# A change to a kernel

A Trainium2 kernel in Tile for eight cores. Each change is traced through the code before it is run; then its result is given, and at the end why.

## The inputs

From the reference program:

~~~python
kernel_name = 'mk_decoder_preln_d1_seqx_r4_d7a339'
~~~

The reference program's inputs, by name, type and shape, before any split over the cores:

~~~text
x: bfloat16 [8, 256, 512]
ctx_2048: bfloat16 [8, 256, 512]
L0_attn_q_w: bfloat16 [512, 512]
L0_attn_q_b: bfloat16 [512]
L0_attn_k_w: bfloat16 [512, 512]
L0_attn_k_b: bfloat16 [512]
L0_attn_v_w: bfloat16 [512, 512]
L0_attn_v_b: bfloat16 [512]
L0_attn_o_w: bfloat16 [512, 512]
L0_attn_o_b: bfloat16 [512]
L0_xattn_ssm_kernel: bfloat16 [32, 512]
L0_xattn_D: bfloat16 [32]
L0_ffn_gate_weight: bfloat16 [16, 512]
L0_ffn_expert_bias: bfloat16 [16]
L0_ffn_gate_proj: bfloat16 [16, 256, 512]
L0_ffn_up_proj: bfloat16 [16, 256, 512]
L0_ffn_down_proj: bfloat16 [16, 512, 256]
L0_ffn_shared_gate: bfloat16 [256, 512]
L0_ffn_shared_up: bfloat16 [256, 512]
L0_ffn_shared_down: bfloat16 [512, 256]
~~~

## The kernel

This version passes the check below.

~~~python
import concourse.bass as bass
import concourse.tile as tile
from concourse import mybir
from concourse.libnrt import ArmIdentity
from concourse.replica_groups import get_dma_mask_from_physical
from contextlib import ExitStack
BF = mybir.dt.bfloat16
FH = mybir.dt.float16
F32 = mybir.dt.float32
I32 = mybir.dt.int32
U32 = mybir.dt.uint32
ALU = mybir.AluOpType
ACT = mybir.ActivationFunctionType
AX = mybir.AxisListType
ENG = mybir.EngineType
NE = 16
H = 32
CS = 0.125
NUNC = 6
NREST = NE - NUNC
NPERS = 5
def pa_of(logical):
    return next(k for k in range(128) if ArmIdentity(k, n=128).logical == logical)
def input_shard_spec():
    b = (("core_a", "core_b", "hbm"), None, None)
    return {"x": b, "ctx_2048": b}
def kernel(tc, ins, outs):
    nc = tc.nc
    out = outs[0]
    x, ctx = ins["x"], ins["ctx_2048"]
    V, S, G, T = nc.vector, nc.scalar, nc.gpsimd, nc.tensor
    kpd = nc.dram_tensor("kp_scratch", [H, 640], FH)
    es = ExitStack()
    with es:
        cp = es.enter_context(tc.tile_pool(name="const", bufs=1))
        ps = es.enter_context(tc.tile_pool(name="ps", bufs=4, space=bass.MemoryType.PSUM))
        psy = es.enter_context(tc.tile_pool(name="psy", bufs=1, space=bass.MemoryType.PSUM))
        psa = es.enter_context(tc.tile_pool(name="psa", bufs=1, space=bass.MemoryType.PSUM))
        sm = es.enter_context(tc.tile_pool(name="small", bufs=2))
        fa = es.enter_context(tc.tile_pool(name="fa", bufs=3))
        tmp = ExitStack()
        bp = tmp.enter_context(tc.tile_pool(name="tmpb", bufs=1))
        bp2 = tmp.enter_context(tc.tile_pool(name="tmpb2", bufs=2))
        def ct(shape, name, dt=F32):
            return cp.tile(shape, dt, name=name)
        pid = nc.sync.partition_id()
        S.preload_act_table_set("natural_log_exp_and_others")
        es.enter_context(tc.manual_schedule(engines={ENG.PE, ENG.SP}))
        kraw = bp.tile([H, 512], BF, name="kraw")
        draw = ct([H, 1], "draw", BF)
        xn = bp.tile([128, 2, 512], BF, name="xn")
        cx = bp.tile([128, 2, 512], BF, name="cx")
        brow = bp.tile([128, 4, 512], BF, name="brow")
        ebias = ct([128, NE], "ebias", BF)
        bcol = ct([NE, 1], "bcol", BF)
        S.dma_start(out=kraw[:], in_=ins["L0_xattn_ssm_kernel"][:, :])
        nc.sync.dma_start(out=xn[:], in_=x[0].rearrange("(t p) d -> p t d", p=128))
        G.dma_start(out=draw[:], in_=ins["L0_xattn_D"][:].unsqueeze(1))
        wT = {}
        def load_w(nm):
            wT[nm] = bp.tile([128, 4, 512], BF, name="w" + nm)
            nc.sync.dma_start_transpose(out=wT[nm][:], in_=ins["L0_attn_%s_w" % nm][:, :])
        load_w("k")
        nc.sync.dma_start(out=cx[:], in_=ctx[0].rearrange("(t p) d -> p t d", p=128))
        load_w("q")
        load_w("v")
        kt = bp.tile([H, 640], FH, name="kt")
        V.memset(kt[:, 512:640], 0.0)
        V.tensor_copy(kt[:, 0:512], kraw[:, ::-1])
        V.tensor_tensor(out=kt[:, 511:512], in0=kraw[:, 0:1], in1=draw[:], op=ALU.add)
        S.dma_start(out=kpd[:, :], in_=kt[:])
        Tz = bp.tile([128, H, 512], FH, name="Tz")
        kd = kpd[:, :]
        for hh in range(4):
            src = bass.AP(kd.tensor, hh * 8 * 640, [[1, 128], [640, 8], [1, 512]])
            nc.sync.dma_start(out=Tz[:, hh * 8:hh * 8 + 8, :], in_=src)
            if hh == 1:
                load_w("o")
        gwT = ct([128, 4, NE], "gwT", BF)
        nc.sync.dma_start_transpose(out=gwT[:], in_=ins["L0_ffn_gate_weight"][:, :])
        idh, idb, id64 = ct([128, 128], "idh", FH), ct([128, 128], "idb", BF), ct([128, 128], "id64", FH)
        idf = ct([128, 128], "idf")
        def diag(t_, v_, b_, s_):
            G.memset(t_[:], 0.0)
            G.affine_select(out=t_[:], in_=t_[:], compare_op=ALU.not_equal, fill=v_, base=b_,
                            pattern=[[s_, 128]], channel_multiplier=1)
        epst = ct([128, 1], "epst")
        V.memset(epst[:], 1e-5)
        eps6 = ct([128, 1], "eps6")
        V.memset(eps6[:], 1e-6 / 256)
        warm = ct([128, 512], "warm", BF)
        V.memset(warm[:], 0.0)
        def keep_busy(n):
            for _ in range(n):
                pw = ps.tile([128, 512], F32, tag="a")
                T.matmul(pw[:], warm[:, 0:128], warm[:], start=True, stop=True)
        keep_busy(14)
        diag(idh, 1.0, 0, -1)
        V.memset(brow[:], 0.0)
        for n, nm in ((1, "k"), (0, "q"), (2, "v"), (3, "o")):
            G.dma_start(out=brow[0:1, n, :], in_=ins["L0_attn_%s_b" % nm][:].unsqueeze(0))
        diag(idb, 1.0, 0, -1)
        ones = bp.tile([128, 256], BF, name="ones")
        V.memset(ones[:], 0.0)
        V.memset(ones[0:1], 1.0)
        onec, oneb, onef = ct([128, 1], "onec", FH), ct([128, 1], "oneb", BF), ct([128, 1], "onef")
        V.memset(onef[:], 1.0)
        V.memset(onec[:], 1.0)
        V.memset(oneb[:], 1.0)
        bmask = bp.tile([128, 128], BF, name="bmask")
        V.memset(bmask[:], 0.0)
        for b in range(4):
            V.memset(bmask[32 * b:32 * b + 32, 32 * b:32 * b + 32], 1.0 / 256)
        def layernorm(src, dst, on_act):
            st = sm.tile([128, 6], F32, tag="st")
            mv = sm.tile([128, 2], F32, tag="mv")
            rs = sm.tile([128, 1], F32, tag="rs")
            V.bn_stats(out=st[:], in_=src)
            V.bn_aggr(out=mv[:], in_=st[:])
            S.activation(rs[:], mv[:, 1:2], ACT.Ln, bias=epst[:])
            S.activation(rs[:], rs[:], ACT.Exp, scale=-0.5)
            if on_act:
                nm = sm.tile([128, 1], F32, tag="nm")
                V.scalar_tensor_tensor(nm[:], mv[:, 0:1], -1.0, rs[:], op0=ALU.mult, op1=ALU.mult)
                S.activation(dst, src, ACT.Identity, bias=nm[:], scale=rs[:])
            else:
                V.tensor_scalar(dst, src, mv[:, 0:1], rs[:], op0=ALU.subtract, op1=ALU.mult)
        def transposed(src, dst, on_act):
            pt = ps.tile([128, 4, 128], FH, tag="a")
            for k in range(4):
                T.transpose(pt[:, k, :], src[:, k * 128:(k + 1) * 128], idh[:])
            if on_act:
                S.copy(dst, pt[:])
            else:
                V.tensor_copy(dst, pt[:])
        h1 = bp.tile([128, 2, 512], FH, name="h1")
        h1T = bp.tile([128, 4, 256], FH, name="h1T")
        for t in range(2):
            layernorm(xn[:, t, :], h1[:, t, :], False)
        for t in range(2):
            transposed(h1[:, t, :], h1T[:, :, t * 128:(t + 1) * 128], t == 1)
        X = [psa.tile([128, 512], F32, name="X%d" % t) for t in range(2)]
        qpT = bp.tile([128, 4, 256], FH, name="qpT")
        kp = bp.tile([128, 2, 512], FH, name="kp")
        vt = bp.tile([128, 2, 512], FH, name="vt")
        attnT = bp.tile([128, 4, 2, 8, 16], FH, name="attnT")
        def elu1(dst, pt, on_act):
            ex = bp2.tile([128, 512], F32, tag="ex")
            rl = bp2.tile([128, 512], F32, tag="rl")
            if on_act:
                S.activation(rl[:], pt[:], ACT.Relu, scale=-1.0)
                S.activation(ex[:], rl[:], ACT.Exp, scale=-1.0)
            else:
                V.tensor_scalar_min(rl[:], pt[:], 0.0)
                S.activation(ex[:], rl[:], ACT.Exp)
            V.scalar_tensor_tensor(dst, pt[:], 0.0, ex[:], op0=ALU.max, op1=ALU.add)
        def token_proj(nm, n, t):
            pt = ps.tile([128, 512], F32, tag="a")
            for k in range(4):
                T.matmul(pt[:], h1T[:, k, t * 128:(t + 1) * 128], wT[nm][:, k, :], start=(k == 0), stop=False)
            T.matmul(pt[:], ones[:, 0:128], brow[:, n, :], start=False, stop=True)
            return pt
        for t in range(2):
            elu1(kp[:, t, :], token_proj("k", 1, t), t == 1)
        cT = bp.tile([128, 4, H, 8], BF, name="cT")
        for k2 in range(2):
            pt = ps.tile([128, 2, 256], BF, tag="a")
            for kk in range(2):
                k = 2 * k2 + kk
                for t in range(2):
                    T.transpose(pt[:, kk, t * 128:(t + 1) * 128], cx[:, t, k * 128:(k + 1) * 128], idb[:])
            for kk in range(2):
                S.mul(cT[:, 3 - 2 * k2 - kk].rearrange("p h i -> p (h i)"), pt[:, kk], CS)
        for m2 in range(2):
            pt = ps.tile([128, 512], F32, tag="a")
            for mm in range(2):
                m = 2 * m2 + mm
                o = pt[:, mm * 256:(mm + 1) * 256]
                for k in range(4):
                    T.matmul(o, wT["q"][:, k, m * 128:(m + 1) * 128], h1T[:, k, :], start=(k == 0), stop=False)
                T.matmul(o, brow[:, 0, m * 128:(m + 1) * 128], ones[:, 0:256], start=False, stop=True)
            elu1(qpT[:, 2 * m2:2 * m2 + 2, :].rearrange("p a b -> p (a b)"), pt, m2 == 1)
        ks = psy.tile([128, 4], F32, tag="y")
        for g in range(4):
            for t in range(2):
                T.matmul(ks[:, g:g + 1], kp[:, t, g * 128:(g + 1) * 128], onec[:], start=(t == 0), stop=(t == 1))
        BD = bp.tile([128, 4, 128], FH, name="BD")
        ZB = bp.tile([128, 4, 128], FH, name="ZB")
        mb = bmask[:].unsqueeze(1).to_broadcast([128, 4, 128])
        V.tensor_tensor(out=ZB[:], in0=mb, in1=ks[:].unsqueeze(2).to_broadcast([128, 4, 128]), op=ALU.mult)
        for t in range(2):
            S.copy(vt[:, t, :], token_proj("v", 2, t)[:])
        kvp = bp.tile([128, H, 4, 36], FH, name="kvp")
        off, offs = 0, []
        for d in range(8):
            n = 8 - d
            offs.append(off)
            V.tensor_tensor(out=kvp[:, :, :, off:off + n].rearrange("p h k a -> p k h a"),
                            in0=cT[:, :, :, 0:n], in1=cT[:, :, :, d:8], op=ALU.mult)
            off += n
        recs = []
        for g2 in range(2):
            den = ps.tile([128, 512], F32, tag="a")
            for gg in range(2):
                g = 2 * g2 + gg
                T.matmul(den[:, gg * 256:(gg + 1) * 256], ZB[:, g, :], qpT[:, g, :], start=True, stop=True)
            rec = bp2.tile([128, 512], F32, tag="rec")
            S.activation(rec[:], den[:], ACT.Ln, bias=eps6[:])
            S.activation(rec[:], rec[:], ACT.Exp, scale=-1.0)
            recs.append(rec)
        kv = ps.tile([128, 4, 128], F32, tag="a")
        for g in range(4):
            for t in range(2):
                T.matmul(kv[:, g, :], kp[:, t, g * 128:(g + 1) * 128], vt[:, t, g * 128:(g + 1) * 128],
                         start=(t == 0), stop=(t == 1))
        V.tensor_tensor(out=BD[:], in0=kv[:], in1=mb, op=ALU.mult)
        perm = bp.tile([128, 128], BF, name="perm")
        G.tensor_copy(perm[:].rearrange("p (i h) -> p i h", i=8), idb[:].rearrange("p (h i) -> p i h", i=8))
        for t in range(2):
            T.matmul(X[t][:], perm[:], xn[:, t, :], start=True, stop=False, skip_group_check=True)
            T.matmul(X[t][:], ones[:, 0:128], brow[:, 3, :], start=False, stop=False, skip_group_check=True)
        diag(idf, 1.0, 0, -1)
        G.dma_start(out=bcol[:], in_=ins["L0_ffn_expert_bias"][:].unsqueeze(1))
        G.dma_start(out=ebias[:], in_=ins["L0_ffn_expert_bias"][:].partition_broadcast(128))
        iotb = ct([128, NE], "iotb", BF)
        G.iota(iotb[:], pattern=[[1, NE]], base=0, channel_multiplier=0, allow_small_or_imprecise_dtypes=True)
        tr16 = ct([NE, NE], "tr16")
        G.memset(tr16[:], 1.0)
        G.affine_select(out=tr16[:], in_=tr16[:], compare_op=ALU.is_gt, fill=0.0, base=0,
                        pattern=[[-1, NE]], channel_multiplier=1)
        iot = ct([NE, NE], "iot")
        G.iota(iot[:], pattern=[[1, NE]], base=0, channel_multiplier=0, allow_small_or_imprecise_dtypes=True)
        evec = ct([NE, 1], "evec")
        G.iota(evec[:], pattern=[[0, 1]], base=0, channel_multiplier=1, allow_small_or_imprecise_dtypes=True)
        tri = ct([128, 2, 4, 4], "tri")
        G.memset(tri[:], 1.0)
        G.affine_select(out=tri[:], in_=tri[:], compare_op=ALU.is_gt, fill=0.0, base=0,
                        pattern=[[0, 2], [1, 4], [-1, 4]], channel_multiplier=0)
        bcf = ct([NE, 1], "bcf")
        G.tensor_copy(bcf[:], bcol[:])
        r1, r2, rank, oh = ct([NE, NE], "r1"), ct([NE, NE], "r2"), ct([NE, 1], "rank"), ct([NE, NE], "oh")
        V.tensor_scalar(r1[:], ebias[0:NE], bcf[:], None, op0=ALU.is_gt)
        V.scalar_tensor_tensor(r2[:], ebias[0:NE], bcf[:], tr16[:], op0=ALU.is_equal, op1=ALU.mult)
        V.tensor_tensor(out=r1[:], in0=r1[:], in1=r2[:], op=ALU.add)
        V.tensor_reduce(out=rank[:], in_=r1[:], op=ALU.add, axis=AX.X)
        V.tensor_scalar(oh[:], iot[:], rank[:], None, op0=ALU.is_equal)
        before, later = ct([NE, NE], "before"), ct([NE, 1], "later")
        V.tensor_tensor(out=before[:], in0=r1[:], in1=idf[0:NE, 0:NE], op=ALU.add)
        V.tensor_scalar(before[:], before[:], -1.0, 1.0, op0=ALU.mult, op1=ALU.add)
        V.tensor_scalar(later[:], rank[:], NUNC - 0.5, None, op0=ALU.is_gt)
        selp = ct([128, NE, 128], "selp", BF)
        G.memset(selp[:], 0.0)
        G.tensor_copy(selp[0:NE, 0:NUNC], oh[:, 0:NUNC].unsqueeze(2).to_broadcast([NE, NUNC, 128]))
        po = psy.tile([1, NUNC], F32, tag="y")
        T.matmul(po[:], evec[:], oh[:, 0:NUNC], start=True, stop=True)
        ordi = ct([1, NUNC], "ordi", I32)
        V.tensor_copy(ordi[:], po[:])
        Y36 = bp.tile([128, 4, 36, H], FH, name="Y36")
        def conv(c):
            h0 = 8 * c
            for nh in (3, 3, 2):
                yt = ps.tile([128, 3, 4, 36], F32, tag="a")
                for hh in range(nh):
                    for d in range(3, -1, -1):
                        T.matmul(yt[:, hh, 0:d + 1, :], Tz[:, h0 + hh, d * 128:(d + 1) * 128],
                                 kvp[:, h0 + hh, 3 - d:4, :], start=(d == 3), stop=(d == 0), skip_group_check=True)
                S.copy(Y36[:, :, :, h0:h0 + nh].rearrange("p k a h -> p h k a"), yt[:, 0:nh])
                h0 += nh
        for g2 in range(2):
            num = ps.tile([128, 512], F32, tag="a")
            for gg in range(2):
                g = 2 * g2 + gg
                T.matmul(num[:, gg * 256:(gg + 1) * 256], BD[:, g, :], qpT[:, g, :], start=True, stop=True)
            V.tensor_tensor(out=attnT[:, 2 * g2:2 * g2 + 2].rearrange("p g t i h -> p (g t) h i"),
                            in0=num[:].rearrange("p (a h i) -> p a h i", a=4, i=8),
                            in1=recs[g2][:].rearrange("p (a h i) -> p a h i", a=4, i=8), op=ALU.mult)
        conv(0)
        for t in range(2):
            for g in range(4):
                T.matmul(X[t][:], attnT[:, g, t].rearrange("p i h -> p (i h)"), wT["o"][:, g, :],
                         start=False, stop=(g == 3), skip_group_check=True)
        diag(id64, 1.0 / (CS * CS), -127, 1)
        backb, backh = ct([128, 128], "backb", BF), ct([128, 128], "backh", FH)
        for b_ in (backb, backh):
            G.tensor_copy(b_[:].rearrange("p (h i) -> p i h", i=8), idb[:].rearrange("p (i h) -> p i h", i=8))
        q2 = bp.tile([128, 2, 512], FH, name="q2")
        qT = bp.tile([128, 4, 2, 8, 16], FH, name="qT")
        Pt = [bp.tile([128, 4, 8, 8, 16], FH, name="P%d" % t) for t in range(2)]
        h3 = ct([128, 2, 512], "h3", FH)
        hT = ct([128, 4, 256], "hT", FH)
        def query(t):
            layernorm(X[t][:], q2[:, t, ::-1], t == 1)
        def products(t, h0, h1_):
            pv = Pt[t][:].rearrange("p k i j h -> p k (i j) h")
            for d in range(8):
                n = 8 - d
                y = Y36[:, :, offs[d]:offs[d] + n, 16 * t + h0:16 * t + h1_]
                E = G if d in (0, 4) else V
                E.tensor_tensor(out=pv[:, :, d:d + 9 * (n - 1) + 1:9, h0:h1_], in0=qT[:, :, t, 0:n, h0:h1_], in1=y, op=ALU.mult)
                if d:
                    E.tensor_tensor(out=pv[:, :, 8 * d:8 * d + 9 * (n - 1) + 1:9, h0:h1_], in0=qT[:, :, t, d:8, h0:h1_],
                                    in1=y, op=ALU.mult)
        def gated(t):
            for k in range(4):
                for i in range(8):
                    T.matmul(X[t][:, (3 - k) * 128:(4 - k) * 128], Pt[t][:, k, i].rearrange("p j h -> p (j h)"), id64[:],
                             start=False, stop=(i == 7), skip_group_check=True)
        query(0)
        query(1)
        conv(1)
        transposed(q2[:, 0, :], qT[:, :, 0].rearrange("p k i h -> p k (i h)"), False)
        conv(2)
        transposed(q2[:, 1, :], qT[:, :, 1].rearrange("p k i h -> p k (i h)"), True)
        products(0, 0, 16)
        conv(3)
        products(1, 0, 8)
        gated(0)
        products(1, 8, 16)
        gated(1)
        xhi, xlo = ct([128, 2, 512], "xhi", BF), ct([128, 2, 512], "xlo", BF)
        for t in range(2):
            layernorm(X[t][:], h3[:, t, :], t == 0)
            S.copy(xhi[:, t], X[t][:])
            V.tensor_tensor(out=xlo[:, t], in0=X[t][:], in1=xhi[:, t], op=ALU.subtract)
        X1b = psa.tile([128, 256], F32, name="X1b")
        parts = (((X[0], 0, 512),), ((X[1], 0, 256), (X1b, 256, 512)))
        def restore(t):
            for x_, a, b in parts[t]:
                for i, part in enumerate((xhi, xlo)):
                    T.matmul(x_[:, 0:b - a], backb[:], part[:, t, a:b], start=(i == 0), stop=False, skip_group_check=True)
        def ordered(t, pool, tag):
            pt = pool.tile([128, 4, 128], F32, tag=tag, name="pt")
            for k in range(4):
                T.matmul(pt[:, k, :], h3[:, t, k * 128:(k + 1) * 128], backh[:], start=True, stop=True)
            S.copy(hT[:, :, t * 128:(t + 1) * 128], pt[:])
        tmp.close()
        fp = es.enter_context(tc.tile_pool(name="fw", bufs=1, reuse_waits="tile"))
        PROJ = ("gate", "up", "down")
        def slot_tiles(nm, pool):
            return (pool.tile([128, 4, 256], BF, name="wg" + nm), pool.tile([128, 4, 256], BF, name="wu" + nm),
                    pool.tile([128, 2, 512], BF, name="wd" + nm))
        def load_slot(s):
            for w_, n in zip(w[s], PROJ):
                nc.sync.dma_start_transpose(
                    out=w_[:], in_=ins["L0_ffn_%s_proj" % n][bass.ds(order[s], 1)].rearrange("e i h -> (e i) h"))
        w = {NE: slot_tiles("s", cp)}
        for s in range(NE):
            w[s] = slot_tiles("p%d" % s, cp if s < NPERS else fp)
        for w_, n in zip(w[NE], PROJ):
            nc.sync.dma_start_transpose(out=w_[:], in_=ins["L0_ffn_shared_" + n][:, :])
        _, order = nc.values_load_multi_w_load_instructions(
            ordi[:], engines=[ENG.SP], min_val=0, max_val=NE - 1,
            skip_runtime_bounds_check_because="a permutation of the experts by construction")
        for s in range(NUNC):
            load_slot(s)
        cwT = ct([128, 256], "cwT", BF)
        G.memset(cwT[:], 0.0)
        acts = fp.tile([128, NE + 1, 2, 256], BF, name="acts")
        def act_of(s):
            return acts[:, s]
        def proj(w_, p_, t0=0, t1=256):
            for c in range(2):
                for k in range(4):
                    T.matmul(p_[:, c, t0:t1], w_[:, k, c * 128:(c + 1) * 128], hT[:, k, t0:t1], start=(k == 0), stop=(k == 3))
        def weights(s):
            wbp = psy.tile([128, 256], F32, tag="y")
            T.matmul(wbp[:], selp[:, s, :], cwT[:], start=True, stop=True)
            return wbp[:].unsqueeze(1).to_broadcast([128, 2, 256])
        def late_act(s, pg, pu):
            sg = fa.tile([128, 2, 256], BF, tag="sg")
            us = fa.tile([128, 2, 256], BF, tag="us")
            S.activation(sg[:], pg[:], ACT.Silu)
            S.copy(us[:], pu[:])
            G.tensor_tensor(out=act_of(s), in0=us[:], in1=sg[:], op=ALU.mult)
        def gate_up(s, late=False):
            pg = ps.tile([128, 2, 256], F32, tag="a")
            pu = ps.tile([128, 2, 256], F32, tag="a")
            proj(w[s][0], pg)
            if late:
                proj(w[s][1], pu)
                late_act(s, pg, pu)
            else:
                sg = fa.tile([128, 2, 256], BF, tag="sg")
                S.activation(sg[:], pg[:], ACT.Silu)
                sw = fa.tile([128, 2, 256], BF, tag="sw")
                V.tensor_tensor(out=sw[:], in0=sg[:], in1=weights(s), op=ALU.mult)
                proj(w[s][1], pu)
                V.tensor_tensor(out=act_of(s), in0=pu[:], in1=sw[:], op=ALU.mult)
        def late_weights(s):
            V.tensor_tensor(out=act_of(s), in0=act_of(s), in1=weights(s), op=ALU.mult)
        def down(t, *slots_):
            for s in slots_:
                for c in range(2):
                    for x_, a, b in parts[t]:
                        T.matmul(x_[:, 0:b - a], act_of(s)[:, c, t * 128:(t + 1) * 128], w[s][2][:, c, a:b],
                                 start=False, stop=(c == 1), skip_group_check=True)
        def halves(s):
            return ps.tile([128, 2, 256], F32, tag="a", name="pg"), ps.tile([128, 2, 256], F32, tag="a", name="pu")
        ordered(0, ps, "a")
        pgs, pus = halves(NE)
        pg0, pu0 = halves(0)
        proj(w[NE][0], pgs, 0, 128)
        proj(w[NE][1], pus, 0, 128)
        proj(w[0][0], pg0, 0, 128)
        ordered(1, psy, "y")
        proj(w[0][1], pu0, 0, 128)
        lg = psy.tile([128, 2, NE], F32, tag="y")
        for t in range(2):
            for k in range(4):
                T.matmul(lg[:, t, :], hT[:, k, t * 128:(t + 1) * 128], gwT[:, k, :], start=(k == 0), stop=(k == 3))
        restore(0)
        restore(1)
        proj(w[NE][0], pgs, 128, 256)
        proj(w[NE][1], pus, 128, 256)
        late_act(NE, pgs, pus)
        proj(w[0][0], pg0, 128, 256)
        proj(w[0][1], pu0, 128, 256)
        late_act(0, pg0, pu0)
        pg1, pu1 = halves(1)
        proj(w[1][0], pg1)
        sc, bi = ct([128, 2, NE], "sc"), ct([128, 2, NE], "bi")
        S.activation(sc[:], lg[:], ACT.Exp, scale=-1.0)
        V.tensor_scalar_add(sc[:], sc[:], 1.0)
        V.reciprocal(sc[:], sc[:])
        V.tensor_tensor(out=bi[:], in0=sc[:], in1=ebias[:].unsqueeze(1).to_broadcast([128, 2, NE]), op=ALU.add)
        pr = ct([128, 2, 4, 6], "pr")
        b4 = bi[:].rearrange("p t (g e) -> p t g e", g=4)
        V.tensor_tensor(out=pr[:, :, :, 0:3], in0=b4[:, :, :, 0:3], in1=b4[:, :, :, 1:4], op=ALU.add)
        V.tensor_tensor(out=pr[:, :, :, 3:5], in0=b4[:, :, :, 0:2], in1=b4[:, :, :, 2:4], op=ALU.add)
        V.tensor_tensor(out=pr[:, :, :, 5:6], in0=b4[:, :, :, 0:1], in1=b4[:, :, :, 3:4], op=ALU.add)
        gs = ct([128, 2, 4], "gs")
        V.tensor_reduce(out=gs[:], in_=pr[:], op=ALU.max, axis=AX.X)
        ga = gs[:].unsqueeze(2).to_broadcast([128, 2, 4, 4])
        gb = gs[:].unsqueeze(3).to_broadcast([128, 2, 4, 4])
        cc2, c2 = ct([128, 2, 4, 2, 4], "cc2"), ct([128, 2, 4, 4], "c2")
        V.tensor_tensor(out=c2[:], in0=ga, in1=gb, op=ALU.is_equal)
        V.tensor_tensor(out=cc2[:, :, :, 0, :], in0=ga, in1=gb, op=ALU.is_gt)
        V.tensor_tensor(out=cc2[:, :, :, 1, :], in0=c2[:], in1=tri[:], op=ALU.mult)
        gr = ct([128, 2, 4], "gr")
        V.tensor_reduce(out=gr[:], in_=cc2[:], op=ALU.add, axis=AX.XY)
        V.tensor_scalar(gr[:], gr[:], 1.5, -1e30, op0=ALU.is_gt, op1=ALU.mult)
        mk = ct([128, 2, NE], "mk")
        V.tensor_tensor(out=mk[:].rearrange("p t (g e) -> p t g e", g=4), in0=b4,
                        in1=gr[:].unsqueeze(3).to_broadcast([128, 2, 4, 4]), op=ALU.add)
        m8, ix = ct([128, 2, 8], "m8"), ct([128, 2, 8], "ix", mybir.dt.uint32)
        for t in range(2):
            V.max(out=m8[:, t, :], in_=mk[:, t, :])
        for t in range(2):
            V.max_index(ix[:, t, :], m8[:, t, :], mk[:, t, :])
        eq4, rp = ct([128, 2, NE, 4], "eq4", BF), ct([128, 2, NE], "rp", BF)
        V.tensor_tensor(out=eq4[:], in0=iotb[:].unsqueeze(1).unsqueeze(3).to_broadcast([128, 2, NE, 4]),
                        in1=ix[:, :, 0:4].unsqueeze(2).to_broadcast([128, 2, NE, 4]), op=ALU.is_equal)
        with nc.allow_low_precision("sums of four zeros and ones"):
            V.tensor_reduce(out=rp[:], in_=eq4[:], op=ALU.add, axis=AX.X)
        acn = psy.tile([NE, 1], F32, tag="y")
        for t in range(2):
            T.matmul(acn[:], rp[:, t, :], oneb[:], start=(t == 0), stop=(t == 1))
        proj(w[1][1], pu1)
        late_act(1, pg1, pu1)
        act1, pos, oh2 = ct([NE, 1], "act1"), ct([NE, 1], "pos"), ct([NE, NREST], "oh2")
        V.tensor_scalar(act1[:], acn[:], 0.5, later[:], op0=ALU.is_gt, op1=ALU.mult)
        cw = ct([128, 2, NE], "cw")
        V.tensor_tensor(out=cw[:], in0=sc[:], in1=rp[:], op=ALU.mult)
        ws = ct([128, 2], "ws")
        V.tensor_reduce(out=ws[:], in_=cw[:], op=ALU.add, axis=AX.X)
        V.tensor_scalar_add(ws[:], ws[:], 1e-20)
        V.reciprocal(ws[:], ws[:])
        V.scalar_tensor_tensor(cw[:], cw[:], 2.5, ws[:].unsqueeze(2).to_broadcast([128, 2, NE]), op0=ALU.mult, op1=ALU.mult)
        pp = psy.tile([NE, 1], F32, tag="y")
        T.matmul(pp[:], before[:], act1[:], start=True, stop=True)
        pg, pu = halves(2)
        proj(w[2][0], pg)
        V.tensor_copy(pos[:], pp[:])
        V.tensor_scalar(oh2[:], iot[:, 0:NREST], pos[:], act1[:], op0=ALU.is_equal, op1=ALU.mult)
        cps = psy.tile([NE, 2, 128], F32, tag="y")
        for t in range(2):
            T.transpose(cps[:, t, :], cw[:, t, :], idf[:])
        V.tensor_copy(cwT[0:NE], cps[:].rearrange("e t p -> e (t p)"))
        proj(w[2][1], pu)
        late_weights(0)
        down(0, NE)
        po2 = psy.tile([1, NREST + 1], F32, tag="y")
        T.matmul(po2[:, 0:NREST], evec[:], oh2[:], start=True, stop=True)
        T.matmul(po2[:, NREST:NREST + 1], act1[:], onef[0:NE], start=True, stop=True)
        ord2 = ct([1, NREST + 1], "ord2", I32)
        V.tensor_copy(ord2[:], po2[:])
        G.tensor_copy(selp[0:NE, NUNC:NE], oh2[:].unsqueeze(2).to_broadcast([NE, NREST, 128]))
        _, late = nc.values_load_multi_w_load_instructions(
            ord2[:], engines=[ENG.SP], min_val=0, max_val=NE - 1,
            skip_runtime_bounds_check_because="experts and their number, below NE by construction")
        order = list(order) + list(late[0:NREST])
        def fill(s):
            with tc.If(late[NREST] > s - NUNC):
                load_slot(s)
                if s + 1 < NE:
                    fill(s + 1)
        fill(NUNC)
        every = fp.tile([128, 8, 2, 512], BF, name="every")
        cc = es.enter_context(tc.collective(replica_groups=[list(range(8))], shared_outs=[every[:]], sems=4))
        cc.wait_entry_barrier(synchronizes=[every[:]])
        def silu(p_):
            sg = fa.tile([128, 2, 256], BF, tag="sg")
            S.activation(sg[:], p_[:], ACT.Silu)
            return sg
        def weighted(s, sg, p_):
            sw = fa.tile([128, 2, 256], BF, tag="sw")
            V.tensor_tensor(out=sw[:], in0=sg[:], in1=weights(s), op=ALU.mult)
            V.tensor_tensor(out=act_of(s), in0=p_[:], in1=sw[:], op=ALU.mult)
        sg2 = silu(pg)
        pg3, pu3 = halves(3)
        proj(w[3][0], pg3)
        late_weights(1)
        sg3 = silu(pg3)
        proj(w[3][1], pu3)
        weighted(2, sg2, pu)
        down(0, 0)
        pg4, pu4 = halves(4)
        proj(w[4][0], pg4)
        sg4 = silu(pg4)
        weighted(3, sg3, pu3)
        proj(w[4][1], pu4)
        weighted(4, sg4, pu4)
        down(0, 1)
        gate_up(5)
        down(0, 2)
        nrest = nc.values_load(ord2[:, NREST:NREST + 1], engines=[ENG.PE, ENG.Activation, ENG.DVE], min_val=0, max_val=NREST,
                               skip_runtime_bounds_check_because="the number of experts with a token, after the first NUNC")
        down(0, NUNC - 3)
        pieces = ((0, 0, 256), (0, 256, 512), (1, 0, 256), (1, 256, 512))
        homes = (X[0][:, 0:256], X[0][:, 256:512], X[1][:, 0:256], X1b[:])
        def down_half(n, *slots_):
            t, a, b = pieces[n]
            for s in slots_:
                for c in range(2):
                    T.matmul(homes[n], act_of(s)[:, c, t * 128:(t + 1) * 128], w[s][2][:, c, a:b],
                             start=False, stop=(c == 1), skip_group_check=True)
        def finish(last):
            down(0, last - 1)
            down(0, last)
        def rest(s):
            with tc.If(nrest > s - NUNC) as cond:
                gate_up(s)
                down(0, s - 2)
                if s + 1 < NE:
                    rest(s + 1)
                else:
                    finish(s)
            with cond.Else():
                finish(s - 1)
        rest(NUNC)
        ov = out.rearrange("r (t m) d -> t m r d", t=2)
        def send(n):
            t, a, b = pieces[n]
            if n % 2:
                V.tensor_copy(every[:, 0, t, a:b], homes[n])
            else:
                S.copy(every[:, 0, t, a:b], homes[n])
            for arm in tc.SwitchCoreId([ENG.Pool], n=128):
                me = arm.logical % 8
                to = ArmIdentity(pa_of(arm.logical - me), n=128).pa
                if me:
                    cc.remote_dma(every[:, me, t, a:b], every[:, 0, t, a:b], remote_sem=cc.sems[n], pid=to.pnc, routing_id=to.rid,
                                  dma_engine_mask=get_dma_mask_from_physical(arm.pa.phys, to.phys))
                else:
                    cc.wait_inc(cc.sems[n], sum(bin(get_dma_mask_from_physical(pa_of(arm.logical + r), to.phys)).count("1")
                                                for r in range(1, 8)), acquire=[every[:, :, t, a:b]])
        def store(n):
            t, a, b = pieces[n]
            for r in range(0, 8, 4):
                nc.sync.dma_start(out=ov[t, :, r:r + 4, a:b], in_=every[:, r:r + 4, t, a:b])
        def second(s):
            with tc.If(nrest > s - NUNC):
                down(1, s)
                if s + 1 < NE:
                    second(s + 1)
        for n in (0, 1):
            send(n)
        for n in (0, 1):
            with tc.If(pid == 0):
                store(n)
        second(NUNC)
        for n in (2, 3):
            down_half(n, NE, *range(NUNC))
        for n in (2, 3):
            send(n)
            with tc.If(pid == 0):
                store(n)
~~~

## The check

Each version is built for the chip and then run in the instruction-level simulator with its race detector on. The run must end, and the outputs must be finite and agree with the reference within bounds. A version can fail by a data race, a semaphore race, a deadlock, NaN or inf, wrong values, a read of memory that it has not written, or a refusal by the build. The simulator fills memory that was never written with NaN and refuses most reads of bytes that still belong to an earlier tile. Tile gives a tile its slot at its first write; tiles of one tag take their slots in the order in which the code first writes them, while other ready work may be reordered; a deadlock over slots is found when the kernel is built. The race detector takes semaphore waits and drains, with what follows from them, as order. Queue order serves between TensorE's matmuls and transposes, except in the row-tile case below; on another engine it does not order a compute instruction's write after an earlier compute instruction's read, whatever the distance. It also counts as data races, when nothing orders them, two engines on one PSUM bank and 32-partition quadrant, reads included; two matmuls from different row tiles of one tiling mode into one bank and quadrant; and two Pool instructions in which different Q7 cores both read or both write the same 16 partitions, the cores being counted from each operand's start partition. A wait on an engine's compute instruction covers its earlier compute instructions. Most reads of SBUF or PSUM bytes last written under another tensor's name are refused, padding included.

## Change 1, to the kernel above

~~~diff
--- before.py
+++ after.py
@@ -94,7 +94,7 @@
             for _ in range(n):
                 pw = ps.tile([128, 512], F32, tag="a")
                 T.matmul(pw[:], warm[:, 0:128], warm[:], start=True, stop=True)
-        keep_busy(14)
+        keep_busy(11)
         diag(idh, 1.0, 0, -1)
         V.memset(brow[:], 0.0)
         for n, nm in ((1, "k"), (0, "q"), (2, "v"), (3, "o")):
@@ -111,14 +111,17 @@
         V.memset(bmask[:], 0.0)
         for b in range(4):
             V.memset(bmask[32 * b:32 * b + 32, 32 * b:32 * b + 32], 1.0 / 256)
-        def layernorm(src, dst, on_act):
+        def layernorm(src, dst, on_act, on_pool=True):
             st = sm.tile([128, 6], F32, tag="st")
             mv = sm.tile([128, 2], F32, tag="mv")
             rs = sm.tile([128, 1], F32, tag="rs")
             V.bn_stats(out=st[:], in_=src)
             V.bn_aggr(out=mv[:], in_=st[:])
-            S.activation(rs[:], mv[:, 1:2], ACT.Ln, bias=epst[:])
-            S.activation(rs[:], rs[:], ACT.Exp, scale=-0.5)
+            if on_pool:
+                G.tensor_scalar(rs[:], mv[:, 1:2], 1e-5, -0.5, op0=ALU.add, op1=ALU.pow)
+            else:
+                S.activation(rs[:], mv[:, 1:2], ACT.Ln, bias=epst[:])
+                S.activation(rs[:], rs[:], ACT.Exp, scale=-0.5)
             if on_act:
                 nm = sm.tile([128, 1], F32, tag="nm")
                 V.scalar_tensor_tensor(nm[:], mv[:, 0:1], -1.0, rs[:], op0=ALU.mult, op1=ALU.mult)
@@ -136,7 +139,7 @@
         h1 = bp.tile([128, 2, 512], FH, name="h1")
         h1T = bp.tile([128, 4, 256], FH, name="h1T")
         for t in range(2):
-            layernorm(xn[:, t, :], h1[:, t, :], False)
+            layernorm(xn[:, t, :], h1[:, t, :], False, False)
         for t in range(2):
             transposed(h1[:, t, :], h1T[:, :, t * 128:(t + 1) * 128], t == 1)
         X = [psa.tile([128, 512], F32, name="X%d" % t) for t in range(2)]
@@ -171,8 +174,9 @@
                     T.transpose(pt[:, kk, t * 128:(t + 1) * 128], cx[:, t, k * 128:(k + 1) * 128], idb[:])
             for kk in range(2):
                 S.mul(cT[:, 3 - 2 * k2 - kk].rearrange("p h i -> p (h i)"), pt[:, kk], CS)
+        spare = psa.tile([128, 512], F32, name="spare")
         for m2 in range(2):
-            pt = ps.tile([128, 512], F32, tag="a")
+            pt = ps.tile([128, 512], F32, tag="a", name="pt") if m2 else spare
             for mm in range(2):
                 m = 2 * m2 + mm
                 o = pt[:, mm * 256:(mm + 1) * 256]
@@ -251,10 +255,6 @@
         selp = ct([128, NE, 128], "selp", BF)
         G.memset(selp[:], 0.0)
         G.tensor_copy(selp[0:NE, 0:NUNC], oh[:, 0:NUNC].unsqueeze(2).to_broadcast([NE, NUNC, 128]))
-        po = psy.tile([1, NUNC], F32, tag="y")
-        T.matmul(po[:], evec[:], oh[:, 0:NUNC], start=True, stop=True)
-        ordi = ct([1, NUNC], "ordi", I32)
-        V.tensor_copy(ordi[:], po[:])
         Y36 = bp.tile([128, 4, 36, H], FH, name="Y36")
         def conv(c):
             h0 = 8 * c
@@ -275,10 +275,17 @@
                             in0=num[:].rearrange("p (a h i) -> p a h i", a=4, i=8),
                             in1=recs[g2][:].rearrange("p (a h i) -> p a h i", a=4, i=8), op=ALU.mult)
         conv(0)
-        for t in range(2):
+        po = psy.tile([1, NUNC], F32, tag="y")
+        T.matmul(po[:], evec[:], oh[:, 0:NUNC], start=True, stop=True)
+        ordi = ct([1, NUNC], "ordi", I32)
+        V.tensor_copy(ordi[:], po[:])
+        def attn_out(t):
             for g in range(4):
                 T.matmul(X[t][:], attnT[:, g, t].rearrange("p i h -> p (i h)"), wT["o"][:, g, :],
                          start=False, stop=(g == 3), skip_group_check=True)
+        attn_out(0)
+        conv(1)
+        attn_out(1)
         diag(id64, 1.0 / (CS * CS), -127, 1)
         backb, backh = ct([128, 128], "backb", BF), ct([128, 128], "backh", FH)
         for b_ in (backb, backh):
@@ -307,7 +314,6 @@
                              start=False, stop=(i == 7), skip_group_check=True)
         query(0)
         query(1)
-        conv(1)
         transposed(q2[:, 0, :], qT[:, :, 0].rearrange("p k i h -> p k (i h)"), False)
         conv(2)
         transposed(q2[:, 1, :], qT[:, :, 1].rearrange("p k i h -> p k (i h)"), True)
@@ -319,11 +325,10 @@
         gated(1)
         xhi, xlo = ct([128, 2, 512], "xhi", BF), ct([128, 2, 512], "xlo", BF)
         for t in range(2):
+            S.copy(xhi[:, t], X[t][:])
             layernorm(X[t][:], h3[:, t, :], t == 0)
-            S.copy(xhi[:, t], X[t][:])
             V.tensor_tensor(out=xlo[:, t], in0=X[t][:], in1=xhi[:, t], op=ALU.subtract)
-        X1b = psa.tile([128, 256], F32, name="X1b")
-        parts = (((X[0], 0, 512),), ((X[1], 0, 256), (X1b, 256, 512)))
+        parts = (((X[0], 0, 512),), ((X[1], 0, 256), (spare, 256, 512)))
         def restore(t):
             for x_, a, b in parts[t]:
                 for i, part in enumerate((xhi, xlo)):
@@ -397,19 +402,19 @@
         def halves(s):
             return ps.tile([128, 2, 256], F32, tag="a", name="pg"), ps.tile([128, 2, 256], F32, tag="a", name="pu")
         ordered(0, ps, "a")
+        restore(0)
         pgs, pus = halves(NE)
         pg0, pu0 = halves(0)
         proj(w[NE][0], pgs, 0, 128)
         proj(w[NE][1], pus, 0, 128)
         proj(w[0][0], pg0, 0, 128)
         ordered(1, psy, "y")
-        proj(w[0][1], pu0, 0, 128)
+        restore(1)
         lg = psy.tile([128, 2, NE], F32, tag="y")
         for t in range(2):
             for k in range(4):
                 T.matmul(lg[:, t, :], hT[:, k, t * 128:(t + 1) * 128], gwT[:, k, :], start=(k == 0), stop=(k == 3))
-        restore(0)
-        restore(1)
+        proj(w[0][1], pu0, 0, 128)
         proj(w[NE][0], pgs, 128, 256)
         proj(w[NE][1], pus, 128, 256)
         late_act(NE, pgs, pus)
@@ -464,8 +469,7 @@
         ws = ct([128, 2], "ws")
         V.tensor_reduce(out=ws[:], in_=cw[:], op=ALU.add, axis=AX.X)
         V.tensor_scalar_add(ws[:], ws[:], 1e-20)
-        V.reciprocal(ws[:], ws[:])
-        V.scalar_tensor_tensor(cw[:], cw[:], 2.5, ws[:].unsqueeze(2).to_broadcast([128, 2, NE]), op0=ALU.mult, op1=ALU.mult)
+        V.scalar_tensor_tensor(cw[:], cw[:], 2.5, ws[:].unsqueeze(2).to_broadcast([128, 2, NE]), op0=ALU.mult, op1=ALU.divide)
         pp = psy.tile([NE, 1], F32, tag="y")
         T.matmul(pp[:], before[:], act1[:], start=True, stop=True)
         pg, pu = halves(2)
@@ -527,7 +531,7 @@
                                skip_runtime_bounds_check_because="the number of experts with a token, after the first NUNC")
         down(0, NUNC - 3)
         pieces = ((0, 0, 256), (0, 256, 512), (1, 0, 256), (1, 256, 512))
-        homes = (X[0][:, 0:256], X[0][:, 256:512], X[1][:, 0:256], X1b[:])
+        homes = (X[0][:, 0:256], X[0][:, 256:512], X[1][:, 0:256], spare[:, 0:256])
         def down_half(n, *slots_):
             t, a, b = pieces[n]
             for s in slots_:
~~~

### Trace

1. The hunks, in order.
- `keep_busy(11)`: three fewer warm matmuls on `ps` tag "a".
- `layernorm` gains `on_pool=True`. That branch computes `rs` with one Pool `tensor_scalar` (add, pow) in place of the ACT Ln/Exp pair. The two calls on `xn` pass `False`.
- A new `psa` tile `spare` [128,512] F32 holds the query projection for m2=0.
- `po`/`ordi` (tag "y") move behind `conv(0)`.
- The output projection is split into `attn_out(0)`, `conv(1)`, `attn_out(1)`; the later `conv(1)` goes.
- `S.copy(xhi...)` moves ahead of the last layernorm.
- `X1b` goes; `parts` and `homes` use `spare`.
- `restore(0)` and `restore(1)` move earlier, and `proj(w[0][1], pu0, 0, 128)` moves behind `lg`.
- `reciprocal` plus a multiply becomes `op1=ALU.divide`.

2. PSUM space. `ps` has 4 slots of one bank, `psy` one, and `psa` had X0, X1 and X1b. The 1 KiB X1b was already padded to a bank. Now `psa` holds X0, X1 and spare: 4+1+3 = 8 banks, which is what exists.

3. Warm matmuls: does rotation break with 11? Each `pw` is written with `start=True` and never read. The later "a" tiles take slots in PE order; nothing indexes a slot by number. No effect on values.

4. Pool branch: are the operands legal? `mv[:, 1:2]` and `rs` are tiles of `sm`, so SBUF; the Trainium skill forbids PSUM to GpSimd, and no PSUM operand appears. The X reads stay on `V.bn_stats`, and the final apply is on V or S. Both constants are immediates. Value: (var + 1e-5)^-0.5, the same as exp(-0.5·ln(var+1e-5)); variance is nonnegative, so the base is positive. The skill pages do not list pow for Pool, so its acceptance remains a small unknown.

5. Who orders `rs`? V writes `mv` with `bn_aggr`, Pool reads it and writes `rs`, then V or S reads `rs` as a scalar. All three name tiles, so Tile places the waits. Could Pool neighbours collide across Q7 cores? The instruction starts at partition 0 over 128 partitions, and neighbours such as `G.tensor_copy(b_...)` and the Pool products also start at 0, so each core keeps its own 16 partitions. With `bufs=2`, the third `rs` write waits for the first one's readers. In `on_act` mode `nm` reads `rs` on V before S uses both, also through tiles.

6. `spare` first life. m2=0: two halves mm=0,1, each with k=0 `start`, four matmuls from wT and one bias matmul that stops. The second half's `start` clears bits over the bank, but the first half is complete and its data stays. `elu1(..., pt, False)` reads all 512 columns on V. m2=1 takes an "a" tile under `name="pt"`. `spare` has no other user until `restore(1)`.

7. `spare` second life. For t=1, `parts[1]` gives (X[1],0,256) and (spare,256,512); `x_[:, 0:b - a]` is columns 0:256. The i=0 matmul has `start=True`, clears the bank's bits and overwrites; i=1 accumulates. Is anything stale in 256:512 read? `homes[3]` is `spare[:, 0:256]`, and `down` uses `[:, 0:b-a]`, again 0:256. No. Old `elu1` readers precede the overwrite by the tile's WAR dependency, and it is the same tensor name, so no foreign bytes are met.

8. `po` move. Its slot "y" follows `ks`, read by the V multiply into `ZB`, and precedes `ordered(1)`. PE order is now conv(0), po, attn_out(0). `oh` depends on Pool's DMA, iota and V, none of which waits for conv(0) in a cycle. `ordi` is still written before SP's `values_load_multi...`, which stands after `tmp.close()`. Nothing on SP between needs PE to be later than that load.

9. `conv(1)` between the projections: needs Tz heads 8 to 15 and all of kvp. SP issued those loads early, without regard to PE. Its three `yt` tiles are evacuated by S.copy into Y36[...,8:16]. `products(0,0,16)` reads heads 0 to 15, so conv(0) and conv(1) must precede it; they do. X[1]'s accumulation is interrupted only by matmuls in other banks, so its bits stay set.

10. Does `xhi` first change values? X[t] is only read by the copy, the layernorm and the subtraction. `xlo` follows `xhi` as before. S and V on one PSUM bank: Tile's bank tracking, as described for same-tensor pairs of engines, serializes them.

11. Early restores. `restore(0)` overwrites X[0] after its readers: bn_stats, the apply, xhi copy and xlo subtraction, all emitted earlier. It needs `backb`, made long before. `restore(1)` sits after `ordered(1)`, which itself needs h3[:,1]; `xlo[:,1]` needs V, X[1] and `xhi[:,1]`. Could PE block something those wait for? xhi, xlo and h3 need the gated matmuls, already earlier on PE. No cycle. First use by `down(0, NE)` comes far later.

12. Slot order after the move. "a" tiles are first written as pt, pgs, pus, pg0, then pu0. The fifth write needs pt freed by `S.copy(hT...)`, which depends on nothing after it. "y": ordered(1)'s tile is freed by its S.copy, then `lg`. `pu0` columns 0:128 are finished for c=0 and c=1 before 128:256 start; `start` clears bits, not data. `late_act(0)` reads afterwards.

13. Division. `(cw * 2.5) / ws`, with `ws` broadcast over 16 experts after the 1e-20 add; same value as multiplying by the reciprocal up to rounding. `ws` sums positive sigmoids, so it is not zero. Shapes [128,2,16] agree, dtype F32, all in SBUF; the skill describes DVE's hardware divide operations.

14. Weighing. Riskiest new access is `restore(1)` writing `spare[:,0:256]` over the query projection; it is closed by the same-tile dependency on `elu1` and by `start=True`. The residual doubt is builder acceptance of Pool pow and DVE divide in this form. No race, cycle or stale read was found, so the forecast is a pass.

Verdict before the run: it passes the check (chance of passing: 85 in 100).

### Result

The version was refused by the build.

~~~text
AssertionError: tensor_scalar on nc.gpsimd: op0=add and op1=pow must each be one of bypass, add, subtract, mult, max, min, is_equal, is_gt, is_ge, is_le, is_lt, the Pool engine's TENSOR_SCALAR op set (neuron-cc: NCC_IXCG966 "Instruction engine check failed (Pool)"; a bit-vector op pair is a Vector-engine-only form there, NCC_IBIR766). not_equal and the bit-vector ops run on nc.vector.tensor_scalar; divide, pow, mod and abs_max on neither engine's tensor_scalar
~~~

## Trying a fix

The build refuses `G.tensor_scalar(rs[:], mv[:, 1:2], 1e-5, -0.5, op0=ALU.add, op1=ALU.pow)`, the default branch that the change added to `layernorm`. `op0=add` is in the printed Pool set; `op1=pow` is not, and the message excludes pow from the Vector `tensor_scalar` too, so changing engine alone is no cure. Steps 4 and 14 left this acceptance open. The repair has to supply (var + 1e-5)^-0.5 with accepted operations. The `Ln` and `Exp` pair, still used for `xn`, does so from the loaded table set; with it, all four calls use one path and `on_pool` has no purpose. No other pow is printed. The one divide stands in `V.scalar_tensor_tensor`, an instruction that the message does not name, so it stays.

~~~diff
--- before.py
+++ after.py
@@ -112,5 +112,5 @@
         for b in range(4):
             V.memset(bmask[32 * b:32 * b + 32, 32 * b:32 * b + 32], 1.0 / 256)
-        def layernorm(src, dst, on_act, on_pool=True):
+        def layernorm(src, dst, on_act):
             st = sm.tile([128, 6], F32, tag="st")
             mv = sm.tile([128, 2], F32, tag="mv")
@@ -118,9 +118,6 @@
             V.bn_stats(out=st[:], in_=src)
             V.bn_aggr(out=mv[:], in_=st[:])
-            if on_pool:
-                G.tensor_scalar(rs[:], mv[:, 1:2], 1e-5, -0.5, op0=ALU.add, op1=ALU.pow)
-            else:
-                S.activation(rs[:], mv[:, 1:2], ACT.Ln, bias=epst[:])
-                S.activation(rs[:], rs[:], ACT.Exp, scale=-0.5)
+            S.activation(rs[:], mv[:, 1:2], ACT.Ln, bias=epst[:])
+            S.activation(rs[:], rs[:], ACT.Exp, scale=-0.5)
             if on_act:
                 nm = sm.tile([128, 1], F32, tag="nm")
@@ -140,5 +137,5 @@
         h1T = bp.tile([128, 4, 256], FH, name="h1T")
         for t in range(2):
-            layernorm(xn[:, t, :], h1[:, t, :], False, False)
+            layernorm(xn[:, t, :], h1[:, t, :], False)
         for t in range(2):
             transposed(h1[:, t, :], h1T[:, :, t * 128:(t + 1) * 128], t == 1)
~~~

No pow remains, and the restored Scalar pair passed in the original kernel, with `epst` still written before it. It adds no tile, and PSUM stays at 4 + 1 + 3 = 8 banks. The moved restores, `conv(1)` and the reused `spare` keep their tile dependencies. The first refusal may have hidden another one: `op1=ALU.divide` in `scalar_tensor_tensor`, whose acceptance is unproved. That is the main doubt; a pass is still likelier. Chance of passing: 77 in 100.

The patched version stopped with an error in the simulator.

~~~text
concourse.bass_interp.WorkerFailure: Worker process crashed during simulation: 1 (exit code 1), 2 (exit code 1), 3 (exit code 1), 4 (exit code 1), 5 (exit code 1), 6 (exit code 1), 7 (exit code 1), 8 (exit code 1)
Worker 1 raised NotImplementedError: DVE TensorScalarPtr wait:S[DVE_88]>=124 out=[dt.float32@cw_1029_set:[[32, 128], [1, 32]]] in=[dt.float32@cw_1029_set:[[32, 128], [1, 32]], 2.5, dt.float32@ws_1031_set:[[2, 128], [1, 2], [0, 16]]] op0=AluOpType.mult reverse0=False op1=AluOpType.divide reverse1=False apply_transpose=False is_tensor_scalar_addr=False is_scalar_tensor_tensor=True is_tensor_tensor_scan=False negate_second_output=False  update:S[DVE_88]++1 layer=timed_kernel: divide has no VectorE implementation on trn2 (neuron-cc rejects it); use GpSimd
(The other workers' errors are in this exception's `raised`, and on stderr.)
~~~

### A second try, on top of the first

The first cause held and its fault is gone: the build accepts the kernel, and a second fault that the refusal hid now shows, the one the first forecast named. All eight workers crashed. Worker 1's message names `scalar_tensor_tensor` on `cw` with 2.5, `op0` mult, `ws` broadcast over 16 experts and `op1` divide, for which VectorE has no implementation on trn2. The change set it off by merging `V.reciprocal(ws[:], ws[:])` and the multiply. A repair must supply cw * 2.5 / ws without a Vector divide. The message suggests GpSimd, but no printed text shows that this three-operand form is accepted there; the `tensor_scalar` set in the first message lacks divide. The reciprocal and the multiply are known to pass, so only that line goes back. No other divide or pow is printed.

~~~diff
--- before.py
+++ after.py
@@ -467,5 +467,6 @@
         V.tensor_reduce(out=ws[:], in_=cw[:], op=ALU.add, axis=AX.X)
         V.tensor_scalar_add(ws[:], ws[:], 1e-20)
-        V.scalar_tensor_tensor(cw[:], cw[:], 2.5, ws[:].unsqueeze(2).to_broadcast([128, 2, NE]), op0=ALU.mult, op1=ALU.divide)
+        V.reciprocal(ws[:], ws[:])
+        V.scalar_tensor_tensor(cw[:], cw[:], 2.5, ws[:].unsqueeze(2).to_broadcast([128, 2, NE]), op0=ALU.mult, op1=ALU.mult)
         pp = psy.tile([NE, 1], F32, tag="y")
         T.matmul(pp[:], before[:], act1[:], start=True, stop=True)
~~~

Both lines now equal those of the passing kernel, so no refused operation is left. They add no tile and no engine, and `ws` is positive after the 1e-20 add. The build with its slot check has already passed. What the crash may still hide is a race or a wrong value late in the run, in the paths through `spare`, the restores and the sends; the trace found the first two ordered. A pass is likely. Chance of passing: 90 in 100.

The patched version passed the check.

The run confirms that the kernel builds and passes with both operators gone; it was not run on a chip, and no run tested `spare`, the moved restores or `conv(1)` alone. The patch cures both faults. It gives up the Pool power and the merged divide; GpSimd, which the second message offers for the divide, stays untried. "all four calls" is wrong: `layernorm` is called six times, and four of those calls took the Pool branch.

## Why change 1 failed

An ALU operator is legal only where that engine's instruction has it. For `pow` in the Pool `tensor_scalar` the rule comes from the build's message. The two calls on `xn` pass `False` for `on_pool`, so the refused line is first built at `query(0)`, whose call takes the default `True`. Before the change the power was taken by ScalarE's Ln and Exp.

The simulator gives the second rule: VectorE has no divide on trn2, in `scalar_tensor_tensor` either. The build let that line through, so it showed only in the run. Before the change `V.reciprocal` and a multiply stood there.

On a chip. The build refuses this version, so no program exists and nothing reaches a chip.

The trace in hindsight. Step 4 went wrong. It called the acceptance of pow "a small unknown", then let the change pass on operand placement and arithmetic alone. The printed code gave a warning: every Pool compute instruction in the passing kernel is a copy, fill, iota, select or `tensor_tensor` with `mult`, and every -0.5 power goes through ACT Ln and Exp. That did not prove refusal, but it made `pow` the riskiest new operator, while step 14 ranked `restore(1)` as the riskiest new access and left both operators as a residual doubt.

Step 13 went wrong too, as the second run showed. It took "DVE's hardware divide operations" as support, but the Trainium skill's page on VectorE describes divide steps inside the reciprocal program, which does not make `divide` an operator of `scalar_tensor_tensor`. Step 14 placed its doubt in the builder's acceptance; for the divide the refusal came from the simulator, after a build that went through.

The patched version keeps the `spare`, `conv(1)` and restore moves of steps 6 to 11.

To carry over. When a change moves arithmetic to another engine or introduces an ALU operator such as `pow` or `divide`, check that exact operator against that engine's instruction, because legal memory and correct algebra do not make the instruction acceptable, and a build that goes through does not prove it either.
